# A change to a kernel

A Trainium2 kernel in raw Bass. Each change is traced through the code before it is run; then its result is given, and at the end why.

## The inputs

From the reference program:

~~~python
kernel_name = 'mk_prb_d1_jaxref_r4_476f96'
~~~

The reference program's inputs, by name, type and shape:

~~~text
L0_attn_u: float32 [1, 2048, 512]
L0_attn_in_proj_w: float32 [2320, 512]
L0_attn_conv_w: float32 [1280, 4]
L0_attn_conv_b: float32 [1280]
L0_attn_dt_bias: float32 [16]
L0_attn_A_log: float32 [16]
L0_attn_D_skip: float32 [16]
L0_attn_norm_w: float32 [1024]
L0_attn_out_proj_w: float32 [512, 1024]
L0_ffn_w_gate_router: float32 [8, 512]
L0_ffn_w_gate_proj: float32 [8, 192, 512]
L0_ffn_w_up_proj: float32 [8, 192, 512]
L0_ffn_w_down_proj: float32 [8, 512, 192]
~~~

## The kernel

This version passes the check below. Parts that the changes do not touch are left out, as marked.

~~~python
from contextlib import ExitStack
import concourse.bass as bass
from concourse import mybir
ALU = mybir.AluOpType
ACT = mybir.ActivationFunctionType
AX = mybir.AxisListType
F32 = mybir.dt.float32
F32R = mybir.dt.float32r
BF16 = mybir.dt.bfloat16
U32 = mybir.dt.uint32
I32 = mybir.dt.int32
SIZES = {F32: 4, F32R: 4, BF16: 2, U32: 4, I32: 4}
# ... lines 13 to 15 left out
INNER, STATE, HEADS, HD, TAPS = 1024, 128, 16, 64, 4
XB = INNER // P
CB = XB + 2
E, F = 8, 192
FH = F // 2
T = TOKENS // P
# ... lines 22 to 65 left out
def need(eng, semaphore, n):
    if n > 0:
        eng.wait_ge(semaphore, n)
# ... lines 69 to 76 left out
def block(nc, x, w_in, w_dtr, w_out, conv_w_in, conv_b_in, dt_bias, a_log, d_skip_in, norm_w_in, w_gu, w_down, ident_in,
          tri_in, row_in, part_in, sel_in, tab_in, out):
    with ExitStack() as ctx:
        def sem(name):
            return ctx.enter_context(nc.semaphore(name))
# ... lines 82 to 136 left out
        carry = sb("carry", [P, XB, 2, HD])
# ... lines 138 to 180 left out
        with ExitStack() as scan_banks:
# ... lines 182 to 184 left out
            pxb = [pb(f"pxb{i}", [P, 4, P]) for i in range(2)]
# ... lines 186 to 203 left out
        pad_out, tab_in_s = sem("pad_out"), sem("tab_in")
# ... lines 205 to 216 left out
        w_hi, w_lo, wo_done = sem("w_hi"), sem("w_lo"), sem("wo_done")
        in_full, inx_free, inz_free, tz_done = sem("in_full"), sem("inx_free"), sem("inz_free"), sem("tz_done")
        halo, tap, ctap, txd, xs_done = sem("halo"), sem("tap"), sem("ctap"), sem("txd"), sem("xs_done")
        bc_in = [sem(f"bc_in{i}") for i in range(2)]
        e2_in, res_in = sem("e2_in"), sem("res_in")
        btr, btok_done, xtr, xdt_done = sem("btr"), sem("btok_done"), sem("xtr"), sem("xdt_done")
        dsub, dec_done, seg, me = sem("dsub"), sem("dec_done"), sem("seg"), sem("me")
        e2_done, cbt, cbm_done, m_done, xdd_done = sem("e2_done"), sem("cbt"), sem("cbm_done"), sem("m_done"), sem("xdd_done")
        st, yoff, ydiag, ye, yd = sem("st"), sem("yoff"), sem("ydiag"), sem("ye"), sem("yd")
        cdec, cadd, yadd, ygate = sem("cdec"), sem("cadd"), sem("yadd"), sem("ygate")
        last_add, last_gate, ysqd, tree = sem("last_add"), sem("last_gate"), sem("ysqd"), sem("tree")
        op, ss, var_done, rstd_done = sem("op"), sem("ss"), sem("var_done"), sem("rstd_done")
        o_done, o_out = sem("o_done"), sem("o_out")
        route_sem, e1, b1, picks_done, pos_done, pos_read = (sem("route"), sem("e1"), sem("b1"), sem("picks_done"),
                                                             sem("pos_done"), sem("pos_read"))
        eidx_done, who_done, part_done, place_done, tok_done = sem("eidx_done"), sem("who_done"), sem("part_done"), sem("place_done"), sem("tok_done")
# ... lines 233 to 239 stand in the diff
        h_hi, h_lo, down, y_done = sem("h_hi"), sem("h_lo"), sem("down"), sem("y_done")
        y_out, may_add = [sem(f"y_out{i}") for i in range(2)], sem("may_add")
        x_g = x.rearrange("(q t p) d -> q p t d", p=P, t=2)
        xn_g = xn_d[0:TOKENS, :].rearrange("(q t p) d -> q p t d", p=P, t=2)
        x_t = x.rearrange("(t p) d -> t p d", p=P)
        out_t = out[0:TOKENS, :].rearrange("(t p) d -> t p d", p=P)
        cs_rows = cs_d.rearrange("(g t) h l -> g (t h) l", t=2)
        def x_of(q):
            return xfirst[q] if q < 2 else xin[q % 2]
        def columns(n):
            convolved, i = PAIRS[n]
            at = (2 * i + (0 if convolved else CB)) * P
            return slice(at, at + 2 * P)
        def slot_part(e, at, n, rows=P):
            return ew[0:rows, e, at:at + n]
        def gu_hi(e):
# ... lines 256 to 258 left out
        def d_hi(e):
            return slot_part(e, 2 * GU, DW, FH)
        def d_lo(e):
            return slot_part(e, 2 * GU + DW, DW, FH)
        def heads(vec, c):
            return vec[c][:, :].rearrange("p (a b) -> p b a", a=2).unsqueeze(3).broadcast_to([P, XB, 2, HD])
        def by_twos(eng, body, first):
            with eng.Fori((first - 1) // 2, (J - 3) // 2) as i:
                body(i * 2 + 1, 1, i)
                body(i * 2 + 2, 0, i + 1)
            for j in range(J - 2, J):
                body(j, j % 2, j // 2)
        def sync(sp):
            def load_x(q):
                need(sp, in_full, NP * (q - 1))
                sp.dma_start(x_of(q)[:, :, :], x_g[q]).then_inc(x_in[q % 2], 16)
            def load_w(n):
                sp.dma_start(w_as_read[:, n, 1, :, :], w_in[:, :, columns(n)]).then_inc(w_raw[n], 16)
            def store_xn(q):
                sp.wait_ge(xn_done, 2 * q + 2)
                sp.dma_start(xn_g[q], x_of(q)[:, :, :]).then_inc(xn_out[q % 2], 16)
            def store_rows(q):
                sp.wait_ge(rows_copied, q + 1)
                sp.dma_start(cs_rows[q], rows_sb).then_inc(cs_out, 16)
            def load_decays(t):
                sp.wait_ge(cs_out, 16 * (t // 2 + 1))
# ... lines 285 to 291 stand in the diff
                                 ).then_inc(e2_in, 16)
            def load_res(t):
                need(sp, o_done, t)
                sp.dma_start(res[:, :], x_t[t]).then_inc(res_in, 16)
            def store(t):
                sp.wait_ge(o_done, t + 1)
                sp.dma_start(out_t[t], o[:, :]).then_inc(o_out, 16)
            load_x(0)
            sp.dma_start(ident[:, :], ident_in).then_inc(ident_in_s, 16)
            load_x(1)
            sp.dma_start(wr_raw[:, :, :], w_dtr).then_inc(wr_in, 16)
            load_w(FIRST[0])
            load_w(FIRST[1])
            sp.dma_start(sel[:, :], sel_in).then_inc(sel_in_s, 16)
            sp.dma_start(bias_bc[:, :], dt_bias.broadcast_to([P, HEADS])).then_inc(dt_in, 16)
            sp.dma_start(a_bc[:, :], a_log.broadcast_to([P, HEADS])).then_inc(dt_in, 16)
# ... lines 308 to 311 left out
                           (norm_w[:, :], norm_w_in)):
                sp.dma_start(to, of).then_inc(c_in, 16)
            for n in range(4, NP):
                load_w(FIRST[n])
            store_xn(0)
            sp.dma_start(row[:, :], row_in.broadcast_to([P, ROW_N])).then_inc(row_in_s, 16)
            sp.dma_start(part[:, :], part_in).then_inc(row_in_s, 16)
            store_xn(1)
            store_rows(0)
            load_decays(0)
            sp.dma_start(wo[:, :, :], w_out).then_inc(wo_in, 16)
            load_decays(1)
            load_decays2(1)
            load_res(0)
            for t in range(T):
# ... lines 327 to 335 stand in the diff
                if c == 0 and g + 1 < G:
                    store_rows(g + 1)
                if t == T - 1:
                    sp.wait_ge(tok_done, 1)
                    load_expert(sp, 3)
                    load_expert(sp, 4)
                if t:
                    store(t - 1)
                    load_res(t)
                if t == T - 3:
                    sp.wait_ge(in_full, NP * (G - 1))
                    sp.dma_start(tabc[:, :], tab_in.broadcast_to([P, TAB_N])).then_inc(tab_in_s, 16)
            sp.wait_ge(ydiag, 2 * T)
            load_expert(sp, 5)
            store(T - 1)
            sp.wait_ge(ss, T)
            load_expert(sp, 6)
            load_expert(sp, 7)
            sp.wait_ge(o_out, 16 * T)
            def may(j, par, r):
                if static(j, 1, 2):
                    sp.wait_ge(y_out[1 - par], 16)
                else:
                    sp.wait_ge(y_out[1 - par], sp.value_load(landed[0:1, bass.ds(j, 1)], min_val=16, max_val=8 * J + 16))
                sp.sem_inc(may_add, 1)
            sp.wait_ge(eidx_done, 3)
            for j in range(1, J):
                may(j, j % 2, j // 2)
        def load_expert(eng, e):
            eng.dma_start(gu_lo(e).bitcast(F32), w_gu[e].rearrange("p k n -> p (k n)")).then_inc(ew_in[e], 16)
            eng.dma_start(d_lo(e).bitcast(F32), w_down[e].rearrange("p k n -> p (k n)")).then_inc(ew_in[e], 16)
        def gpsimd(pool):
# ... lines 368 to 388 left out
            def factor(t):
                pool.wait_ge(var_done, t + 1)
                need(pool, o_done, t)
                pool.tensor_tensor(rstd[:, :], var[:, :], nhalf[:, 0:1], ALU.pow).then_inc(rstd_done, 1)
            for t in range(T):
                g, c = t // 2, t % 2
                if t < T - 1:
                    pool.wait_ge(xdt_done, 2 * t + 2)
                    pool.wait_ge(dec_done, t + 1)
                    need(pool, st, t)
                    pool.tensor_tensor(xdd[:, :, :, :], xdt[:, :, :, :], heads(dec, c), ALU.mult).then_inc(xdd_done, 1)
                if c == 0 and g + 2 < G:
                    root(g + 2)
                if 0 < t < T - 1:
                    sums(t - 1)
                if t == T - 1:
                    factor(t - 1)
                if t == T - 1:
                    break
                if t:
                    pool.wait_ge(yoff, 2 * t)
# ... lines 410 to 415 stand in the diff
                    pool.tensor_tensor(y[:, :, :], y[:, :, :], e2[:, :, :], ALU.add).then_inc(yadd, 1)
                    pool.wait_ge(yadd, t)
                pool.wait_ge(inz_free, NZ * (g + 1))
                pool.tensor_tensor(y[:, :, :], y[:, :, :], zs[g % 2][:, :, c * P:(c + 1) * P], ALU.mult).then_inc(ygate, 1)
            def gather(j):
                if j >= 2:
                    pool.wait_ge(gtr, j - 1 + CR)
                pool.indirect_dma_start(xg[j % 2][:, :], None, xn_d,
                                        bass.IndirectOffsetOnAxis(ap=idx[:, j:j + 1], axis=0)
                                        ).then_inc(xg_in[j % 2], 16)
            def add_rows(j):
                pool.wait_ge(y_done, j + 1 + CR)
                if j == 0:
                    pool.wait_ge(o_out, 16 * T)
                else:
                    pool.wait_ge(may_add, j)
                if j >= 2:
                    pool.wait_ge(y_out[j % 2], 16 * (j // 2))
                pool.indirect_dma_start(out, bass.IndirectOffsetOnAxis(ap=idx[:, j:j + 1], axis=0),
                                        yo[j % 2][:, :], None, compute_op=ALU.add).then_inc(y_out[j % 2], 16)
            pool.wait_ge(idx_done, 1)
            pool.wait_ge(pad_out, 64)
            pool.wait_ge(in_full, NP * G)
            for i in range(2):
                pool.wait_ge(xn_out[i], 16 * (G // 2))
            for j in range(4):
                gather(j)
            factor(T - 1)
            for j in range(1, J + 2):
                if j + 3 < J:
# ... lines 446 to 455 stand in the diff
            act.wait_ge(ew_in[e], 32)
            act.copy(gu_hi(e), gu_lo(e).bitcast(F32)).then_inc(gu_hi_done, 1)
        def down_high(act, e):
            act.copy(d_hi(e), d_lo(e).bitcast(F32)).then_inc(d_hi_done, 1)
        def gate_up_low(dve, e):
            dve.wait_ge(gu_hi_done, e + 1)
            dve.tensor_tensor(gu_lo(e), gu_lo(e).bitcast(F32), gu_hi(e).bitcast(F32), ALU.subtract
                              ).then_inc(gu_lo_done, 1)
        def down_low(dve, e):
            dve.wait_ge(d_hi_done, e + 1)
            dve.tensor_tensor(d_lo(e), d_lo(e).bitcast(F32), d_hi(e).bitcast(F32), ALU.subtract).then_inc(d_lo_done, 1)
        def turned_half(q, half):
            return (py if q == 1 else pxb)[half][:, :, :].rearrange("p (k a) l -> p k (a l)", k=2)
        def router_out(q):
            if q == 0:
                return po[0:2 * C, 0:GT], po[:, GT:GT + 2 * C]
            bank = pxb[0][:, :, :].rearrange("p b l -> p (b l)")
# ... lines 473 to 480 left out
        def scalar(act):
# ... lines 482 to 489 left out
            def router_rows(q):
                act.wait_ge(r_done, q + 1)
                need(act, j_done, q)
# ... lines 493 to 502 left out
            def stage(g, n):
# ... lines 504 to 507 left out
                if convolved:
                    if i == 0:
                        need(act, ctap, g * (3 * CB))
# ... lines 511 to 527 left out
            def decay_factors(t):
                c = t % 2
                act.wait_ge(dsub, t + 1)
                need(act, cdec, t - 2)
                act.activation(dec[c][:, :], dec[c][:, :], ACT.Exp)
                act.activation(cd[c][:, :], m[c][:, :, P - 1], ACT.Exp).then_inc(dec_done, 1)
                act.wait_ge(dec_done, t + 1)
            def kernel_part(t, part, parts):
                c = t % 2
                for hd in range(HEADS * part // parts, HEADS * (part + 1) // parts):
                    act.activation(m[c][:, hd, :], m[c][:, hd, :], ACT.Relu, bias=cs_tok[:, t % RING, hd:hd + 1],
                                   scale=-1.0).then_inc(seg, 1)
                if part == parts - 1:
                    act.wait_ge(seg, t * HEADS + HEADS)
                    act.activation(m[c][:, :, :], m[c][:, :, :], ACT.Exp, scale=-1.0).then_inc(me, 1)
            def square(t):
                need(act, ss, t)
                if t == 0:
# ... lines 546 to 557 stand in the diff
            group_high(0)
            weight_high(0)
            group_high(1)
            act.wait_ge(dt_in, 32)
            act.activation(a_bc[:, :], a_bc[:, :], ACT.Exp).then_inc(a_done, 1)
            weight_high(1)
            router_rows(0)
            weight_high(2)
            router_rows(1)
            weight_high(3)
            scores(0)
            scores(1)
            step_exp(0)
            weight_high(4)
            act.wait_ge(prep, 4)
            stage(0, 0)
# ... lines 574 to 593 left out
            for t in range(T):
                g, c = t // 2, t % 2
                taken = TAKEN[c] if g < G - 1 else ()
                more = t < T - 1
                prepares = g + 2 < G
                act.wait_ge(btr, t + 1)
                need(act, st, t)
                act.copy(btok[:, :], pk_b).then_inc(btok_done, 1)
                if t == T - 1:
                    gate_up_high(act, 1)
                    down_high(act, 1)
# ... lines 605 to 621 left out
                if more:
# ... lines 623 to 633 left out
                if more:
# ... lines 635 to 644 left out
                if more:
                    kernel_part(t + 1, 3, 4)
                if t == 0:
                    stage(1, 3)
                    act.wait_ge(st, 1)
                    for half in range(2):
                        act.copy(carry[:, 4 * half:4 * half + 4, :, :].rearrange("p b a d -> p (b a d)"),
                                 pxb[half][:, :, :].rearrange("p b l -> p (b l)")).then_inc(cadd, 1)
                if t == T - 2:
                    act.wait_ge(who_done, 1)
                    act.activation(who[:, :, 1, :], who[:, :, 2, :], ACT.Copy, scale=part[:, 0:1]).then_inc(part_done, 1)
                    gate_up_high(act, 0)
                    down_high(act, 0)
# ... lines 658 to 667 left out
                if static(j, 0):
                    act.wait_ge(prob_done, 1)
                if not static(j, 0, 1):
                    act.wait_ge(y_out[par], r * 16)
                act.activation(yo[par][:, :], pd[par][:, :], ACT.Copy,
                               scale=prob[:, bass.ds(j, 1)]).then_inc(y_done, 1)
            def body(j, par, r):
                act.wait_ge(gu, j + 1)
                act.wait_ge(hg_done, j + CR)
                act.activation(th[:, :], pg[par][:, 0:F], ACT.Tanh, scale=0.5).then_inc(th_done, 1)
                if not static(j, J - 2, J - 1):
                    high(j + 2, par)
                if not static(j, 0):
                    result(j - 1, 1 - par, r - 1 + par)
                act.wait_ge(htr, j + 1)
                act.copy(hh[par][:, :, :], ph[par]).then_inc(h_hi, 1)
# ... lines 684 to 699 stand in the diff
            norm = Chain(dve, ln_d)
            time = Chain(dve, soft)
            route = Chain(dve, route_sem)
            def statistics(q):
                dve.wait_ge(x_in[q % 2], 16 * (q // 2 + 1))
                need(dve, xn_done, 2 * (q - 1))
                for c in range(2):
                    dve.bn_stats(stats[q % 2][:, c, :], x_of(q)[:, c, :]).then_inc(bn_done, 1)
            def spread(q):
                st_q = stats[q % 2]
                dve.wait_ge(bn_done, 2 * q + 2)
                need(dve, rstdx_done, q)
                need(dve, xn_done, 2 * q)
                norm.step(dve.tensor_tensor(dif[:, :], st_q[:, :, 1], st_q[:, :, 4], ALU.subtract))
                norm.step(dve.scalar_tensor_tensor(out=veps[:, :], in0=st_q[:, :, 2], scalar=D * EPS, in1=st_q[:, :, 5],
                                                   op0=ALU.add, op1=ALU.add))
# ... lines 716 to 724 left out
            def normalise(q):
                dve.wait_ge(rstdx_done, q + 1)
                norm.after()
                for c in range(2):
                    xx = x_of(q)[:, c, :]
                    dve.tensor_scalar(xx, xx, mean[:, c:c + 1], rstdx[:, c:c + 1], ALU.subtract, ALU.mult
                                      ).then_inc(xn_done, 1)
            def group_low(q):
# ... lines 733 to 735 left out
                for half in range(2):
                    ks = slice(2 * half, 2 * half + 2)
                    dve.wait_ge(xh_done, 2 * q + half + 1)
                    dve.tensor_tensor(xl[q % 2][:, ks, :], turned_half(q, half), xh[q % 2][:, ks, :].bitcast(F32),
                                      ALU.subtract).then_inc(xl_done, 1)
            def weight_low(n):
                k = FIRST[n]
                dve.wait_ge(w_hi, n + 1)
                dve.tensor_tensor(whl[:, k, 1, :, :], w_as_read[:, k, 1, :, :], whl[:, k, 0, :, :].bitcast(F32),
                                  ALU.subtract).then_inc(w_lo, 1)
            def time_step(q, n):
# ... lines 747 to 780 left out
                else:
                    dve.wait_ge(a_done, 1)
                    dve.wait_ge(dt_done, passes(q))
                    need(dve, cum_done, q)
# ... lines 785 to 816 left out
            def decay_differences(t):
# ... lines 818 to 820 left out
                need(dve, xdd_done, t - 1)
                dve.tensor_tensor(dec[c][:, :], m[c][:, :, P - 1], cs_tok[:, t % RING, :], ALU.subtract).then_inc(dsub, 1)
# ... lines 823 to 851 left out
            def choose(part):
                if part == 0:
# ... lines 854 to 856 left out
                    route.step(dve.tensor_tensor(stri_b[:, :], tri[:, :], ident[:, :], ALU.subtract))
# ... lines 858 to 876 left out
                else:
# ... lines 878 to 885 left out
                    dve.tensor_tensor(m2[:, :], p2[:, :], m1[:, :], ALU.subtract).then_inc(b1, 1)
            def place_of(part):
                ppos = pxb[1][:, :, :].rearrange("p b l -> p (b l)")[:, 0:(T + 1) * E].rearrange("p (t e) -> p t e", e=E)
# ... lines 889 to 920 left out
            def probabilities():
# ... lines 922 to 929 left out
                for n in range(3):
                    route.after()
                    route.step(dve.tensor_copy(pieces[:, n, :], pp[:, :]))
                    if n < 2:
                        route.after()
                        route.step(dve.tensor_tensor(pp[:, :], pp[:, :], pieces[:, n, :], ALU.subtract))
            def table_one():
                dve.wait_ge(ctap, 3 * CB * G)
                dve.wait_ge(tab_in_s, 16)
# ... lines 939 to 953 left out
            def table():
                def given(n):
                    return pi[0][:, :, :].rearrange("p a l -> p (a l)")[:, n * J:(n + 1) * J]
                rows, pads = w1[:, :, :], w2[:, :, :]
                rows, pads = (a.rearrange("p t e -> p (t e)")[:, 0:J] for a in (rows, pads))
                route.step(dve.tensor_scalar(pads, tabc[:, TAB["pad"]], part[:, 0:1], None, ALU.add))
                dve.wait_ge(tok_done, 1)
                route.step(dve.tensor_scalar(rows, given(0), float(P), None, ALU.mult))
                route.step(dve.tensor_copy(prob[:, :], given(3)))
                route.after()
                route.step(dve.tensor_tensor(rows, rows, given(1), ALU.add))
                route.step(dve.scalar_tensor_tensor(out=pads, in0=given(2), scalar=-1.0, in1=pads, op0=ALU.add, op1=ALU.mult))
                route.step(dve.tensor_tensor(prob[:, :], prob[:, :], given(4), ALU.add))
                route.after()
                dve.tensor_tensor(idx[:, :], rows, pads, ALU.subtract).then_inc(idx_done, 1)
                dve.tensor_tensor(prob[:, :], prob[:, :], given(5), ALU.add).then_inc(prob_done, 1)
            def experts_of_tiles():
                by_step = ef[:, :].rearrange("o (i two) -> o two i", two=2)
                low, high = slice(0, (J - 3) // 2), slice(1, (J - 1) // 2)
                route.after()
                route.step(dve.tensor_tensor(ecmp[:, :, :], tabc[0:1, TAB["tile"]].unsqueeze(2).broadcast_to([1, J, E]),
                                             end[0:1, :].unsqueeze(1).broadcast_to([1, J, E]), ALU.is_ge))
                route.after()
                route.step(dve.tensor_reduce(ef[:, 0:J], ecmp[:, :, :], AX.X, ALU.add))
                route.after()
                route.step(dve.tensor_scalar(ef[:, 0:J], ef[:, 0:J], float(E - 1), None, ALU.min))
                route.after()
                dve.tensor_copy(eidx[:, :], ef[:, 0:J]).then_inc(eidx_done, 1)
                route.step(dve.scalar_tensor_tensor(out=pf[:, :], in0=by_step[:, 1, high], scalar=float(E),
                                                    in1=by_step[:, 0, high], op0=ALU.mult, op1=ALU.add))
                route.after()
                route.step(dve.scalar_tensor_tensor(out=pf[:, :], in0=pf[:, :], scalar=float(E),
                                                    in1=by_step[:, 1, low], op0=ALU.mult, op1=ALU.add))
                route.after()
                route.step(dve.scalar_tensor_tensor(out=pf[:, :], in0=pf[:, :], scalar=float(E),
                                                    in1=by_step[:, 0, low], op0=ALU.mult, op1=ALU.add))
                route.after()
                dve.tensor_copy(packed[:, :], pf[:, :]).then_inc(eidx_done, 1)
                route.step(dve.tensor_tensor(ecmp[:, 1:J, 0], ef[:, 1:J], ef[:, 0:J - 1], ALU.is_gt))
                route.after()
                dve.wait_ge(tab_in_s, 16)
                dve.wait_ge(ctap, 3 * CB * G)
                route.step(dve.scalar_tensor_tensor(out=ecmp[:, 1:J, 1], in0=ecmp[:, 1:J, 0], scalar=16.0,
                                                    in1=tabc[0:1, TAB["lag"]][:, 1:J], op0=ALU.mult, op1=ALU.add))
                route.after()
                dve.tensor_copy(landed[:, 1:J], ecmp[:, 1:J, 1]).then_inc(eidx_done, 1)
            statistics(0)
            spread(0)
            statistics(1)
            normalise(0)
            spread(1)
            dve.wait_ge(wr_hi, 1)
            dve.tensor_tensor(wrs[:, :, C:2 * C], wr_raw[:, :, :], wrs[:, :, 0:C].bitcast(F32), ALU.subtract
                              ).then_inc(wr_done, 1)
            normalise(1)
            group_low(0)
            weight_low(0)
            group_low(1)
            weight_low(1)
# ... lines 1013 to 1035 left out
            for t in range(T):
# ... lines 1037 to 1040 left out
                more = t < T - 1
                prepares = g + 2 < G
                def decayed(half):
                    blocks = slice(4 * half, 4 * half + 4)
                    dve.wait_ge(yoff, (t - 1) * 2 + half + 1)
                    dve.wait_ge(e2_done, t)
                    dve.tensor_tensor(e2[:, blocks, :], py[0][:, :, :], e2[:, blocks, :], ALU.mult).then_inc(ye, 1)
                def own(half):
                    dve.wait_ge(ydiag, t * 2 + half + 1)
                    if half == 0:
                        need(dve, op, t)
                        need(dve, ysqd, t)
                        if t == 0:
                            dve.wait_ge(xn_out[1], 16)
                    for b in range(4 * half, 4 * half + 4):
                        ins = dve.scalar_tensor_tensor(
# ... lines 1057 to 1071 stand in the diff
                    dve.wait_ge(xtr, t * 2 + half + 1)
                    dve.tensor_tensor(
                        xdt[:, 4 * half:4 * half + 4, :, :], pxb[half][:, :, :].rearrange("p b (a d) -> p b a d", a=2),
                        dt_tok[:, t % RING, :].rearrange("p (a b) -> p b a", a=2)[:, 4 * half:4 * half + 4, :]
                        .unsqueeze(3).broadcast_to([P, 4, 2, HD]), ALU.mult).then_inc(xdt_done, 1)
                dve.wait_ge(cbt, t + 1)
                dve.tensor_tensor(cbm[:, :], pk_cb, tri[:, :], ALU.mult).then_inc(cbm_done, 1)
                if t == 0:
                    stage(0, 8)
                elif c == 0:
                    if g + 1 < G:
                        cumulated(g + 1)
                    if prepares:
                        statistics(g + 2)
                        spread(g + 2)
                if t == T - 1:
                    for n in (0, 3, 4, 5):
                        table_given(n)
                    table_place(1)
                dve.wait_ge(me, t + 1)
                dve.wait_ge(cbm_done, t + 1)
                dve.tensor_tensor(m[c][:, :, :], m[c][:, :, :], cbm[:, :].unsqueeze(1).broadcast_to([P, HEADS, P]),
                                  ALU.mult).then_inc(m_done, 1)
                if more:
                    decay_differences(t + 1)
                if t == T - 3:
                    place_of(0)
# ... lines 1099 to 1104 stand in the diff
                    stage(1, 0)
                    statistics(2)
                    spread(2)
                    own(0)
                if c == 0 and prepares:
                    normalise(g + 2)
                if t == 0:
                    decay_rows(1)
                    stage(1, 1)
                if t == T - 4:
                    choose(0)
                for n in taken[:2] if t else ():
                    stage(g + 1, n)
                    if t == T - 4:
                        choose(n + 1)
                if t == T - 3:
                    probabilities()
                if t == T - 1:
                    decayed(0)
                    table()
# ... lines 1125 to 1131 stand in the diff
                if c == 0 and prepares:
                    group_low(g + 2)
                if t:
                    decayed(1)
                if 0 < t < T - 2:
                    variance(t - 1)
                if t:
# ... lines 1139 to 1145 stand in the diff
                    finish(t - 1)
                if c == 1 and prepares:
                    time_steps(g + 2, 10, 14)
# ... lines 1149 to 1163 stand in the diff
                    time_steps(g + 2, 14, 18)
            for done in (hg_done, x_lo):
                dve.sem_inc(done, CR)
            dve.sem_inc(h_lo, 2)
            dve.sem_inc(h_done, 2)
            def low(j, par):
                dve.wait_ge(x_hi, j + 1)
                dve.tensor_tensor(xgl[par][:, :, :], px[par][:, :, :], xgh[par][:, :, :].bitcast(F32),
                                  ALU.subtract).then_inc(x_lo, 1)
            def body(j, par, r):
                dve.wait_ge(th_done, j + 1)
                dve.scalar_tensor_tensor(out=hg[:, :], in0=th[:, :], scalar=1.0, in1=pg[par][:, 0:F],
                                         op0=ALU.add, op1=ALU.mult).then_inc(hg_done, 1)
                dve.wait_ge(hg_done, j + 1 + CR)
                if not static(j, 0):
                    dve.wait_ge(htr, j)
                dve.tensor_tensor(h[:, :], hg[:, :], pg[par][:, F:2 * F], ALU.mult).then_inc(h_done, 1)
                if not static(j, J - 2, J - 1):
                    low(j + 2, par)
                dve.wait_ge(h_hi, j + 1)
# ... lines 1184 to 1201 stand in the diff
                if convolved:
                    pe.wait_ge(inx_free, NX * g + i + 1)
                else:
                    pe.wait_ge(inz_free, NZ * g + i + 1)
            def turn_group(q):
                pe.wait_ge(xn_done, 2 * q + 2)
                if q >= 2:
                    pe.wait_ge(xdt_done, 2 * (2 * (q - 2)) + 2)
                for half in range(2):
                    for k in range(2):
                        for c in range(2):
                            kk = 2 * half + k
                            tr = pe.transpose(turned_half(q, half)[:, k, c * P:(c + 1) * P],
                                              x_of(q)[:, c, kk * P:(kk + 1) * P], ident[:, :])
                    tr.then_inc(turned, 1)
            def router(q):
# ... lines 1218 to 1262 left out
            def count_picks():
                ppos = pxb[1][:, :, :].rearrange("p b l -> p (b l)")[:, 0:(T + 1) * E].rearrange("p (t e) -> p t e", e=E)
                pe.wait_ge(picks_done, 1)
                pe.wait_ge(xdt_done, 2 * (T - 3) + 2)
                pe.matmul(ppos.rearrange("p t e -> p (t e)"), stri_b[:, :], picks[:, :, :].rearrange("p t e -> p (t e)"),
                          start=True, stop=False)
                for t in range(T):
                    mm = pe.matmul(ppos[:, t + 1:T + 1, :], ones_b[:, :], picks[:, t:t + 1, :].broadcast_to([P, T - t, E]),
                                   start=False, stop=t == T - 1)
                mm.then_inc(pos_done, 1)
            def tokens():
                pair_free(G - 1, NP - 1)
                pair_free(G - 1, NP - 2)
                pe.wait_ge(who_done, 5)
                pe.wait_ge(part_done, 1)
                given = pi[0][:, :, :].rearrange("p a l -> p (a l)")[:, 0:WHO * J]
                for n in range(2 * T):
                    if n % T == 0:
                        pe.wait_ge(place_done, n // T + 1)
                    mm = pe.matmul(given, place[:, n, :], who[:, n, :, :].rearrange("p c j -> p (c j)"),
# ... lines 1283 to 1296 stand in the diff
                if t < T - 2:
                    pe.wait_ge(tree, 3 * t + 3)
                    pe.matmul(pk_ss, ysq[:, 0, :], ones[:, :], start=True, stop=True).then_inc(ss, 1)
                    return
                pe.wait_ge(ysqd, t + 1)
                if t == T - 1:
                    pe.wait_ge(var_done, t)
                for b in range(XB):
                    mm = pe.matmul(pk_ss, ysq[:, b, :], ones[:, :], start=b == 0, stop=b == XB - 1)
                mm.then_inc(ss, 1)
            pe.wait_ge(ident_in_s, 16)
            turn_group(0)
            turn_group(1)
            router(0)
            router(1)
            join(0)
# ... lines 1313 to 1322 left out
            for t in range(T):
# ... lines 1324 to 1331 left out
                def off(half):
                    need(pe, ye, (t - 1) * 2 + half)
                    for b in range(4):
                        cols = carry[:, 4 * half + b, :, :].rearrange("p a d -> p (a d)")
                        mm = pe.matmul(py[0][:, b, :], cols, xs[par][:, XB + 1, tok], start=True, stop=True)
                    mm.then_inc(yoff, 1)
                def diag(half):
                    need(pe, yd, t * 2 + half)
# ... lines 1340 to 1345 left out
                need(pe, var_done, t - 1)
                need(pe, cbm_done, t)
# ... lines 1348 to 1352 left out
                need(pe, cadd, t * 2)
                for half in range(2):
                    for b in range(4):
                        tr = pe.transpose(pxb[half][:, b, :], xs[par][:, 4 * half + b, tok], ident[:, :])
# ... lines 1357 to 1421 left out
                for half in range(2):
                    mm = pe.matmul(pxb[half][:, :, :].rearrange("p b l -> p (b l)"), btok[:, :],
                                   xdd[:, 4 * half:4 * half + 4, :, :].rearrange("p b a d -> p (b a d)"),
                                   start=True, stop=True)
                mm.then_inc(st, 1)
# ... lines 1427 to 1441 left out
                at, n, rows = ww
                return ew[0:rows, bass.ds(e, 1), at + k * n:at + (k + 1) * n].rearrange("p e n -> p (e n)")
            def gate_up(j, par, e):
                pe.wait_ge(x_lo, j + 1 + CR)
                pe.wait_ge(h_done, j + 1)
                if static(j, *range(E)):
                    pe.wait_ge(gu_lo_done, j + 1)
                n = 0
                for xx, ww in ((xgh, guh), (xgh, gul), (xgl, guh)):
                    for k in range(KD):
                        mm = pe.matmul(pg[par][:, 0:2 * F], xx[par][:, k, :], of(ww, e, k), start=n == 0, stop=n == 11)
                        n += 1
                mm.then_inc(gu, 1)
            def down_product(j, par, e):
                pe.wait_ge(h_lo, j + 3)
# ... lines 1457 to 1466 stand in the diff
                        mm = pe.matmul(pd[par][:, :], xx[par][:, k, :], of(ww, e, k), start=n == 0, stop=n == 5)
                        n += 1
                mm.then_inc(down, 1)
            def turn_hidden(j, par):
                pe.wait_ge(h_done, j + 3)
                pe.wait_ge(h_lo, j + 1)
                if static(j, 0):
                    pe.wait_ge(var_done, T)
                for k in range(2):
                    tr = pe.transpose(ph[par][:, k, :], h[:, k * FH:(k + 1) * FH], ident[:, :])
                tr.then_inc(htr, 1)
            def expert_of(j):
                return pe.value_load(eidx[0:1, bass.ds(j, 1)], min_val=0, max_val=E - 1)
            def body(j, par, r):
                if static(j, 0):
# ... lines 1482 to 1506 left out
            for j in range(9):
                body(j, j % 2, j // 2)
            by_twos(pe, body, 9)
# ... lines 1510 to 1566 left out
~~~

## The check

Each version is built for the chip and then run in the instruction-level simulator with its race detector on. The run must end, and the outputs must be finite and agree with the reference within bounds. A version can fail by a data race, a semaphore race, a deadlock, NaN or inf, wrong values, a read of memory that it has not written, or a refusal by the build. The simulator fills memory that was never written with NaN and refuses most reads of bytes that still belong to an earlier tile. The race detector takes semaphore waits and drains, with what follows from them, as order. Queue order serves between TensorE's matmuls and transposes, except in the row-tile case below; on another engine it does not order a compute instruction's write after an earlier compute instruction's read, whatever the distance. It also counts as data races, when nothing orders them, two engines on one PSUM bank and 32-partition quadrant, reads included; two matmuls from different row tiles of one tiling mode into one bank and quadrant; and two Pool instructions in which different Q7 cores both read or both write the same 16 partitions, the cores being counted from each operand's start partition. A wait on an engine's compute instruction covers its earlier compute instructions. Most reads of SBUF or PSUM bytes last written under another tensor's name are refused, padding included.

## Change 1, to the kernel above

~~~diff
--- before.py
+++ after.py
@@ -233,7 +233,6 @@
         prob_done, idx_done = sem("prob_done"), sem("idx_done")
         ew_in = [sem(f"ew_in{e}") for e in range(E)]
         gu_hi_done, d_hi_done, gu_lo_done, d_lo_done = sem("gu_hi"), sem("d_hi"), sem("gu_lo"), sem("d_lo")
-        d_lo_pool = sem("d_lo_pool")
         xg_in = [sem(f"xg_in{i}") for i in range(2)]
         gtr, x_hi, x_lo, gu = sem("gtr"), sem("x_hi"), sem("x_lo"), sem("gu")
         th_done, hg_done, h_done, htr = sem("th_done"), sem("hg_done"), sem("h_done"), sem("htr")
@@ -285,7 +284,10 @@
                 need(sp, ydiag, 2 * (t - 1))
                 sp.dma_start(m[t % 2][:, :, :], cs_d[t].unsqueeze(0).broadcast_to([P, HEADS, P])).then_inc(bc_in[t % 2], 16)
             def load_decays2(t):
-                need(sp, yadd, t - 1)
+                if t < T - 1:
+                    need(sp, yadd, t - 1)
+                else:
+                    sp.wait_ge(last_add, 2)
                 for half in range(2):
                     sp.dma_start(e2[half * HD:(half + 1) * HD, :, :],
                                  cs_d[t][half * XB:(half + 1) * XB, :].unsqueeze(0).broadcast_to([HD, XB, P])
@@ -327,9 +329,11 @@
                 g, c = t // 2, t % 2
                 if c == 0 and g + 2 < G:
                     load_x(g + 2)
+                if t > 1 and c == 0:
+                    load_decays2(t)
                 if 0 < t < T - 1:
                     load_decays(t + 1)
-                if t > 1:
+                if t > 1 and c == 1:
                     load_decays2(t)
                 if c == 0 and g + 2 < G:
                     store_xn(g + 2)
@@ -410,6 +414,8 @@
                     pool.wait_ge(cadd, 2 * t)
                     pool.tensor_tensor(carry[:, :, :, :], carry[:, :, :, :], heads(cd, c), ALU.mult).then_inc(cdec, 1)
                     factor(t - 1)
+                if t == T - 2:
+                    continue
                 pool.wait_ge(yd, 2 * t + 2)
                 if t:
                     pool.wait_ge(ye, 2 * t)
@@ -446,10 +452,6 @@
                     gather(j + 3)
                 if j >= 2:
                     add_rows(j - 2)
-                if 2 <= j < E:
-                    pool.wait_ge(d_hi_done, j + 1)
-                    pool.tensor_tensor(d_lo(j), d_lo(j).bitcast(F32), d_hi(j).bitcast(F32), ALU.subtract
-                                       ).then_inc(d_lo_pool, 1)
             for i in range(2):
                 pool.wait_ge(y_out[i], 16 * ((J + 1 - i) // 2))
         def gate_up_high(act, e):
@@ -546,12 +548,15 @@
                     act.wait_ge(xn_out[0], 16)
                 if t == T - 1:
                     for half in range(2):
-                        act.wait_ge(last_gate, half + 1)
+                        act.wait_ge(last_gate, half + 3)
                         ins = act.activation(ysq[:, 4 * half:4 * half + 4, :], y[:, 4 * half:4 * half + 4, :],
                                              ACT.Square)
                     ins.then_inc(ysqd, 1)
                     return
-                act.wait_ge(ygate, t + 1)
+                if t < T - 2:
+                    act.wait_ge(ygate, t + 1)
+                else:
+                    act.wait_ge(last_gate, 2)
                 act.activation(ysq[:, :, :], y[:, :, :], ACT.Square).then_inc(ysqd, 1)
             act.wait_ge(wr_in, 16)
             act.copy(wrs[:, :, 0:C], wr_raw[:, :, :]).then_inc(wr_hi, 1)
@@ -684,16 +689,16 @@
             gate_up_high(act, 2)
             down_high(act, 2)
             square(T - 1)
+            gate_up_high(act, 3)
+            down_high(act, 3)
             high(0, 0)
             high(1, 1)
-            gate_up_high(act, 3)
-            down_high(act, 3)
             for j in range(7):
                 body(j, j % 2, j // 2)
-                if j in (0, 1, 3, 4):
-                    gate_up_high(act, (4, 5, 5, 6, 7)[j])
-                if j in (0, 2, 4, 5):
-                    down_high(act, (4, 4, 5, 5, 6, 7)[j])
+                if j in (1, 4, 5, 6):
+                    down_high(act, j + 1 if j > 4 else 3 + (j + 2) // 3)
+                if j in (0, 2, 3, 4):
+                    gate_up_high(act, j + 3 if j else 4)
             by_twos(act, body, 7)
             result(J - 1, (J - 1) % 2, (J - 1) // 2)
         def vector(dve):
@@ -1057,15 +1062,23 @@
                             out=y[:, b, :], in0=xs[par][:, b, tok], scalar=d_skip[:, b:b + 1],
                             in1=py[1][:, b - 4 * half, :], op0=ALU.mult, op1=ALU.add)
                     ins.then_inc(yd, 1)
-                    if t == T - 1:
+                    if t >= T - 2:
                         blocks = slice(4 * half, 4 * half + 4)
+                        done = 2 * (t - T + 2) + half + 1
                         dve.wait_ge(yd, t * 2 + half + 1)
                         dve.wait_ge(ye, (t - 1) * 2 + half + 1)
                         dve.tensor_tensor(y[:, blocks, :], y[:, blocks, :], e2[:, blocks, :], ALU.add
                                           ).then_inc(last_add, 1)
-                        dve.wait_ge(last_add, half + 1)
+                        dve.wait_ge(last_add, done)
                         dve.tensor_tensor(y[:, blocks, :], y[:, blocks, :], zs[par][:, blocks, tok], ALU.mult
                                           ).then_inc(last_gate, 1)
+                def carried():
+                    dve.wait_ge(cdec, t)
+                    dve.wait_ge(st, t + 1)
+                    for half in range(2):
+                        sl = carry[:, 4 * half:4 * half + 4, :, :].rearrange("p b a d -> p (b a d)")
+                        dve.tensor_tensor(sl, pxb[half][:, :, :].rearrange("p b l -> p (b l)"), sl,
+                                          ALU.add).then_inc(cadd, 1)
                 need(dve, ydiag, t * 2)
                 dve.wait_ge(dt_done, passes(g))
                 for half in range(2):
@@ -1099,6 +1112,7 @@
                     place_of(1)
                 elif t == T - 2:
                     table_one()
+                    decayed(0)
                     table_place(0)
                 if t == 0:
                     cumulated(1)
@@ -1125,7 +1139,7 @@
                     variance(t - 1)
                 if c == 0 and 0 < g < G - 1:
                     decay_rows(g + 1)
-                if more and t:
+                if 0 < t < T - 2:
                     decayed(0)
                 if c == 1 and prepares:
                     time_steps(g + 2, 0, 10)
@@ -1139,7 +1153,7 @@
                     own(0)
                 if t == T - 2:
                     variance(t - 1)
-                    experts_of_tiles()
+                    carried()
                 for n in taken[2:3]:
                     stage(g + 1, n)
                 if t:
@@ -1149,15 +1163,12 @@
                 own(1)
                 if t == T - 1:
                     break
-                if t:
-                    dve.wait_ge(cdec, t)
-                    dve.wait_ge(st, t + 1)
-                for half in range(2) if t else ():
-                    sl = carry[:, 4 * half:4 * half + 4, :, :].rearrange("p b a d -> p (b a d)")
-                    dve.tensor_tensor(sl, pxb[half][:, :, :].rearrange("p b l -> p (b l)"), sl,
-                                      ALU.add).then_inc(cadd, 1)
+                if 0 < t < T - 2:
+                    carried()
                 for n in taken[3:4]:
                     stage(g + 1, n)
+                if t == T - 3:
+                    experts_of_tiles()
                 for n in taken[4:]:
                     stage(g + 1, n)
                 if c == 1 and prepares:
@@ -1184,18 +1195,21 @@
                 dve.tensor_tensor(hl[par][:, :, :], ph[par], hh[par][:, :, :].bitcast(F32),
                                   ALU.subtract).then_inc(h_lo, 1)
             gate_up_low(dve, 0)
+            gate_up_low(dve, 1)
             down_low(dve, 0)
             low(0, 0)
             low(1, 1)
-            gate_up_low(dve, 1)
+            gate_up_low(dve, 2)
             variance(T - 1)
             down_low(dve, 1)
             finish(T - 1)
-            for j in range(7):
+            for j in range(9):
                 body(j, j % 2, j // 2)
-                if j + 2 < E:
-                    gate_up_low(dve, j + 2)
-            by_twos(dve, body, 7)
+                if j in (0, 2, 3, 5, 6, 7):
+                    down_low(dve, (2, 0, 3, 4, 0, 5, 6, 7)[j])
+                if j in (0, 1, 3, 4, 5):
+                    gate_up_low(dve, (3, 4, 0, 5, 6, 7)[j])
+            by_twos(dve, body, 9)
         def tensor(pe):
             def pair_free(g, n):
                 convolved, i = pair(g, n)
@@ -1283,14 +1297,14 @@
                                    start=n == 0, stop=n == 2 * T - 1)
                 mm.then_inc(tok_done, 1)
             def project(t):
-                if t < T - 1:
+                if t < T - 2:
                     pe.wait_ge(ygate, t + 1)
                 need(pe, o_done, t)
                 if t == 0:
                     pe.wait_ge(wo_done, XB)
                 for b in range(XB):
-                    if t == T - 1 and b % 4 == 0:
-                        pe.wait_ge(last_gate, b // 4 + 1)
+                    if t >= T - 2 and b % 4 == 0:
+                        pe.wait_ge(last_gate, 2 * (t - T + 2) + b // 4 + 1)
                     mm = pe.matmul(po[:, :], y[:, b, :], wo[:, b, :], start=b == 0, stop=b == XB - 1)
                 mm.then_inc(op, 1)
             def squares(t):
@@ -1457,10 +1471,7 @@
                 if not static(j, 0):
                     pe.wait_ge(y_done, j - 1 + CR)
                 if static(j, *range(E)):
-                    if j < 2:
-                        pe.wait_ge(d_lo_done, j + 1)
-                    else:
-                        pe.wait_ge(d_lo_pool, j - 1)
+                    pe.wait_ge(d_lo_done, j + 1)
                 n = 0
                 for xx, ww in ((hh, dh), (hh, dl), (hl, dh)):
                     for k in range(2):
~~~

### Trace

1. The diff by hunk.
 - Semaphores: `d_lo_pool` goes.
 - `load_decays2`: for T-1 the wait is `last_add` 2 instead of `yadd`. In the SP loop, even t loads e2 before m, odd t after.
 - Pool: `continue` at T-2 drops the y add, the gate, `yadd` and `ygate` there. The Pool `d_lo` subtracts go.
 - ACT: `square` waits `last_gate` 2 at T-2 and half+3 at T-1. The weight split order changes.
 - DVE `own`: the add and gate run for both T-2 and T-1. `carried()` becomes a function, called before `own(1)` at T-2.
 - DVE: `decayed(0)` at T-2 moves up beside `table_one`. `experts_of_tiles()` moves from T-2 to the end of T-3.
 - DVE expert loop: nine static trips, all eight `down_low` on DVE.
 - PE: `project` waits `last_gate` for T-2 and T-1; `down_product` waits `d_lo_done` j+1.

2. Counts of `last_add` and `last_gate`. `done = 2 * (t - T + 2) + half + 1` gives 1, 2 at T-2 and 3, 4 at T-1. `square(T-2)` waits 2, `square(T-1)` waits 3 and 4, and `project` waits 1, 2 and then 3, 4. The counts agree.

3. Does anything still wait for the Pool's skipped increments? Pool `yadd` now ends at T-3. `load_decays2(T-2)` needs T-3, and T-1 uses `last_add` 2, which is the last read of e2 at T-2. `ygate` at T-2 is awaited by neither `square` nor `project` now. The Pool's `inz_free` wait also goes, so zs at T-2 must be ordered for DVE otherwise. The writers of zs and the stage bodies are left out, so this stays unjudged.

4. SP order. At t=T-2 (c=0), `load_decays2(T-2)` waits `yadd` T-3, which the Pool gives in iteration T-3, before anything of T-2. Then `load_decays(T-1)` needs `ydiag` 2(T-2), given by PE for chunks up to T-3. At T-1 the e2 load waits `last_add` 2, from DVE `own(1)` at T-2, which needs nothing from SP iteration T-1. No cycle shows.

5. `carried()` at T-2 waits `cdec` T-2 and `st` T-1. The Pool reaches `cdec` after `yoff` 2(T-2) and `cadd` 2(T-2), both from earlier trips or PE, and issues it before its `continue`. The xdd that `st` needs waits `xdt_done` and `dec_done`, both earlier. `own(1)` is not on that path in the printed lines.

6. Weight order. ACT `gate_up_high` runs 0, 1, 2, 3, then 4 (j=0), 5 (j=2), 6 (j=3), 7 (j=4). `down_high` runs 0 to 3, then 4 (j=1, 3+3//3), 5 (j=4), 6 (j=5), 7 (j=6). DVE `gate_up_low` runs 0, 1, 2, 3 (j=0), 4 (j=1), 5 (j=3), 6 (j=4), 7 (j=5). `down_low` runs 0, 1, 2 (j=0), 3 (j=2), 4 (j=3), 5 (j=5), 6 (j=6), 7 (j=7). Each counter rises in expert order, so wait e+1 names the right expert, and every low part follows an earlier ACT trip. `result(6)` in ACT trip 7 needs expert 6's low part, issued after DVE body 6. That is not circular. The PE body order is left out.

7. `experts_of_tiles()` at T-3. Its first data instruction reads `tabc[0:1, TAB["tile"]]`. Who orders that read after the DMA `sp.dma_start(tabc[:, :], ...).then_inc(tab_in_s, 16)`? Inside the function, `dve.wait_ge(tab_in_s, 16)` stands only before the "lag" read, after the compare, the reduce and two copies. Before the change the function ran at T-2 after `table_one()`, which waits `tab_in_s` 16 as one of its first lines. Now `table_one()` still runs at T-2, one iteration later than the read.

8. Could an unseen DVE line at T-3 wait for the table earlier? SP issues the DMA at the end of its iteration T-3, behind `store(T-4)` and `load_res(T-3)`, both waiting `o_done` T-3. The call `finish(t - 1)` for T-4 is in DVE iteration T-3; its body is left out, but `finish` is where chunk T-4's output would complete, so `o_done` T-3 follows it. A wait for `tab_in_s` in `place_of` or `probabilities`, which stand earlier in that trip, would then hang the passing version.
 After `finish(T-4)` come `own(1)` (printed waits: `ydiag`, plus `yd`, `ye`, `last_add` only for t >= T-2), `carried()` (`cdec`, `st`), one `stage`, then the read. None of the printed ones names `tab_in_s`. The `stage` body is left out. `route.after()` refers to the chain on `route_sem`.

9. Could order come through another engine? The DMA increments only `tab_in_s`; the printed waiters are `experts_of_tiles` and `table_one`, both on DVE. SP issues the transfer and moves on. Issue does not mean landed: the Trainium skill's DMA page says the data is there only once the full completion increment has arrived, and gives about 2 µs fixed cost. The DVE read of the tile columns and the DMA write of the same SBUF bytes are therefore unordered.

10. What of `ctap` 3*CB*G inside the same function, now ahead of `taken[4:]`? DVE `stage(0, 8)` follows `xtr` and `cbt` of chunk 0, which need every convolved block, so pair 8 is a z pair. If `taken[4:]` holds only the last pair, the wait is met. `TAKEN` is left out, so a hang here cannot be asserted.

11. Weighing. The unordered access of steps 7 to 9 holds on every schedule, whether or not the bytes happen to land in time. `own(1)`, two 512-wide adds and a stage lie between, so the DMA may well land first and leave the values right, with the race reported. If it does not land, the read meets bytes not yet written as `tabc`, a secondary possibility. A hang through `ctap` ranks lower. The forecast is a data race on `tabc` between SP's DMA and the DVE compare.

Verdict before the run: it fails with a data race (chance of passing: 8 in 100).

### Result

The version failed with a data race.

~~~text
RaceCondition: Single-core race (core 0)
READ(tabc_156) without proper synchronization with prior op WRITE(tabc_156) that updates tab_in to 16, but this READ only waited on tab_in >= 0. The prior op is SDMA packets on HWDGE queue of SP (qSPDynamicHW) engines 0,1,2,3,4,5,6,7,8,9,10,11,12,13,14,15 (#114 on engine 0).
Prior Instruction I-380 :  SP DMACopy wait:S[in_full]>=63 out=[dt.float32@tabc_156_set:[[277, 128], [1, 277]]] in=[dt.float32@in_tab_in_set:[[0, 128], [1, 277]]] queue=qSPDynamicHW mode=Copy oob_is_err=True cce_op=AluOpType.bypass single_packet=False ant_dge_precooked=True  update:S[tab_in]+=16
Current Instruction I-4593 : DVE TensorTensor wait:S[route]>=37 out=[dt.float32@ecmp_153_set:[[312, 1], [1, 312]]] in=[dt.float32@tabc_156_set:[[277, 1], [1, 39], [0, 8]], dt.float32@end_143_set:[[8, 1], [0, 39], [1, 8]]] op=AluOpType.is_ge  update:S[route]++1
~~~

## Trying a fix

Steps 7 to 9 already found this fault. Reader I-4593 is the first `ALU.is_ge` compare, with `route` 37 as its only wait; writer I-380 is SP's table DMA, which adds 16 to `tab_in`. The compare needs that wait, and the `ctap` wait that `table_one()` formerly supplied, before it.

~~~diff
--- before.py
+++ after.py
@@ -976,4 +976,6 @@
                 by_step = ef[:, :].rearrange("o (i two) -> o two i", two=2)
                 low, high = slice(0, (J - 3) // 2), slice(1, (J - 1) // 2)
+                dve.wait_ge(tab_in_s, 16)
+                dve.wait_ge(ctap, 3 * CB * G)
                 route.after()
                 route.step(dve.tensor_tensor(ecmp[:, :, :], tabc[0:1, TAB["tile"]].unsqueeze(2).broadcast_to([1, J, E]),
@@ -997,6 +999,4 @@
                 route.step(dve.tensor_tensor(ecmp[:, 1:J, 0], ef[:, 1:J], ef[:, 0:J - 1], ALU.is_gt))
                 route.after()
-                dve.wait_ge(tab_in_s, 16)
-                dve.wait_ge(ctap, 3 * CB * G)
                 route.step(dve.scalar_tensor_tensor(out=ecmp[:, 1:J, 1], in0=ecmp[:, 1:J, 0], scalar=16.0,
                                                     in1=tabc[0:1, TAB["lag"]][:, 1:J], op0=ALU.mult, op1=ALU.add))
~~~

Both waits now precede every table read in `experts_of_tiles()`, so the compare follows the full count of 16. SP issues the DMA after `o_done` T-3, which likely comes from `finish(T-4)`, earlier in the same DVE trip, so no cycle appears. The `ctap` wait could hang only if `taken[4:]` held a convolved pair; it already stood in this function. A second fault elsewhere in the large change, such as the order of `zs` at T-2, remains possible but less likely. Chance of passing: 82 in 100.

The patched version passed the check.

The run confirms that the race is gone and that the `ctap` wait at T-3 does not hang; the patched version was not run on a chip. The `tab_in_s` move cures the fault. The `ctap` move is more order than the message asks for: "The compare needs that wait, and the `ctap` wait" goes too far in its second half. The patch gives up any overlap of the compare and the copies to `eidx` and `packed` with outstanding taps, and keeps the whole change.

## Why change 1 failed

In the passing kernel the lines of `experts_of_tiles()` ran at T-2 after `table_one()`, whose `tab_in_s` wait protected the compare. The rule is the check's, that semaphore waits give order, and the Trainium skill's DMA page agrees that only the full increment of 16 means that all data has landed. A chip has the same unordered read and could take stale tile columns, giving wrong expert indices, if the DMA were late (not run).

The trace in hindsight. The forecast before the first run was right, and steps 7 to 9 decided it.

Step 8's "one `stage`" and its place of `o_done` in `finish` rest on left-out lines, as does step 10's pair order.

The patched version settles the open doubts for the check. It keeps the `ctap` wait inside `experts_of_tiles()` at T-3, so step 10's hang does not occur. It also keeps the Pool `continue`, so step 3's doubt over `zs` closes too.

To carry over. When a function that reads a DMA-loaded table is moved earlier, look for the semaphore wait before its first read, inside it or in what still runs ahead of it; a wait in a former predecessor, or further down in the function, does not cover that read.
